# Bounded in-flight row scatters on the GpSimd queue, with the layer-1 lead-in moved later in the layer-0 expert loop

A Trainium2 kernel in raw Bass, reviewed for correctness before it was run.

## The reference

~~~python
import numpy as np
import jax
import jax.numpy as jnp
def _softmax(x, axis=-1):
    return jax.nn.softmax(x, axis=axis)
def _gelu(x):
    return jax.nn.gelu(x, approximate=True)
def _silu(x):
    return jax.nn.silu(x)
def _sigmoid(x):
    return jax.nn.sigmoid(x)
def _layernorm(x, axis=-1, eps=1e-05):
    m = jnp.mean(x, axis=axis, keepdims=True)
    v = jnp.var(x, axis=axis, keepdims=True)
    return (x - m) / jnp.sqrt(v + eps)
def _scatter_add(tgt, idx, src, axis=0):
    return tgt.at[idx].add(src)
def _segment_sum(src, seg, n):
    return jax.ops.segment_sum(src, seg, n)
kernel_name = 'mk_recurrent_d2_jaxref_r8_415e50'
def setup_inputs(seed: int=0):
    np.random.seed(seed)
    _w = jnp.asarray
    def _L0_attn_setup():
        import jax, jax.numpy as jnp
        import numpy as np
        B, S, D = (4, 512, 128)
        def _scan_causal(x_scan, a):
            def step(h, inp):
                a_t, x_t = inp
                h = a_t * h + x_t
                return (h, h)
            h0 = jnp.zeros(x_scan.shape[::2], dtype=x_scan.dtype)
            xs = (jnp.swapaxes(a, 0, 1), jnp.swapaxes(x_scan, 0, 1))
            _, out = jax.lax.scan(step, h0, xs)
            return jnp.swapaxes(out, 0, 1)
        key = jax.random.key(seed)
        ks = jax.random.split(key, 4)
        scale = 1.0 / np.sqrt(D)
        x = jax.random.normal(ks[0], (B, S, D), dtype=jnp.float32)
        Wg = jax.random.normal(ks[1], (D, D), dtype=jnp.float32) * scale
        Wv = jax.random.normal(ks[2], (D, D), dtype=jnp.float32) * scale
        Wd = jax.random.normal(ks[3], (D, D), dtype=jnp.float32) * scale
        bg = jnp.zeros((D,), dtype=jnp.float32)
        bv = jnp.zeros((D,), dtype=jnp.float32)
        bd = jnp.ones((D,), dtype=jnp.float32)
        return {'x': x, 'Wg': Wg, 'bg': bg, 'Wv': Wv, 'bv': bv, 'Wd': Wd, 'bd': bd}
    _L0_attn_in = _L0_attn_setup()
    def _L0_ffn_setup():
        import jax, jax.numpy as jnp
        import numpy as np
        D_MODEL = 128
        FFN_DIM = 256
        NUM_EXPERTS = 8
        NUM_GROUPS = 4
        EXPERTS_PER_GROUP = NUM_EXPERTS // NUM_GROUPS
        TOP_K = 2
        GROUPS_TOP_K = 1
        EPS = 1e-09
        def _topk_normalized(scores, k):
            vals, idx = jax.lax.top_k(scores, k)
            vals = vals / (jnp.sum(vals, axis=-1, keepdims=True) + EPS)
            return (vals, idx)
        key = jax.random.key(seed)
        ks = jax.random.split(key, 6)
        B, S = (2, 128)
        x = jax.random.normal(ks[0], (B, S, D_MODEL), dtype=jnp.float32)
        sd = 0.02
        macro_w = jax.random.normal(ks[1], (D_MODEL, NUM_GROUPS), dtype=jnp.float32) * sd
        micro_w = jax.random.normal(ks[2], (NUM_GROUPS, D_MODEL, EXPERTS_PER_GROUP), dtype=jnp.float32) * sd
        gate_w = jax.random.normal(ks[3], (NUM_EXPERTS, D_MODEL, FFN_DIM), dtype=jnp.float32) * sd
        up_w = jax.random.normal(ks[4], (NUM_EXPERTS, D_MODEL, FFN_DIM), dtype=jnp.float32) * sd
        down_w = jax.random.normal(ks[5], (NUM_EXPERTS, FFN_DIM, D_MODEL), dtype=jnp.float32) * sd
        return {'x': x, 'macro_w': macro_w, 'micro_w': micro_w, 'gate_w': gate_w, 'up_w': up_w, 'down_w': down_w}
    _L0_ffn_in = _L0_ffn_setup()
    def _L1_attn_setup():
        import jax, jax.numpy as jnp
        import numpy as np
        EPS = 1e-06
        CHUNK = 128
        def _feature_map(x):
            return jax.nn.elu(x) + 1.0
        def _linear_attention(q, k, v):
            B, T, D = q.shape
            C = CHUNK
            N = T // C
            qc = q.reshape(B, N, C, D).transpose(1, 0, 2, 3)
            kc = k.reshape(B, N, C, D).transpose(1, 0, 2, 3)
            vc = v.reshape(B, N, C, D).transpose(1, 0, 2, 3)
            mask = jnp.tril(jnp.ones((C, C), bool))
            def step(carry, inp):
                key_sum, kv_sum = carry
                qi, ki, vi = inp
                A = jnp.einsum('bcd,bsd->bcs', qi, ki)
                A = jnp.where(mask, A, 0.0)
                num = jnp.einsum('bcs,bse->bce', A, vi) + jnp.einsum('bcd,bde->bce', qi, kv_sum)
                den = A.sum(-1) + jnp.einsum('bcd,bd->bc', qi, key_sum) + EPS
                out_i = num / den[..., None]
                key_sum = key_sum + ki.sum(1)
                kv_sum = kv_sum + jnp.einsum('bcd,bce->bde', ki, vi)
                return ((key_sum, kv_sum), out_i)
            init = (jnp.zeros((B, D), q.dtype), jnp.zeros((B, D, D), q.dtype))
            (key_sum, kv_sum), out = jax.lax.scan(step, init, (qc, kc, vc))
            out = out.transpose(1, 0, 2, 3).reshape(B, T, D)
            return (out, key_sum, kv_sum)
        def _reference_tuple_inner(chunk, Wq, bq, Wk, bk, Wv, bv, Wo, bo):
            q = _feature_map(chunk @ Wq.T + bq)
            k = _feature_map(chunk @ Wk.T + bk)
            v = chunk @ Wv.T + bv
            attn, key_sum, kv_sum = _linear_attention(q, k, v)
            out = attn @ Wo.T + bo
            return (out, key_sum, kv_sum)
        key = jax.random.key(seed)
        ks = jax.random.split(key, 9)
        B, T, D = (4, 256, 128)
        s = 1.0 / np.sqrt(D)
        f32 = jnp.float32
        return {'chunk': jax.random.normal(ks[0], (B, T, D), f32), 'Wq': jax.random.normal(ks[1], (D, D), f32) * s, 'bq': jnp.zeros((D,), f32), 'Wk': jax.random.normal(ks[2], (D, D), f32) * s, 'bk': jnp.zeros((D,), f32), 'Wv': jax.random.normal(ks[3], (D, D), f32) * s, 'bv': jnp.zeros((D,), f32), 'Wo': jax.random.normal(ks[4], (D, D), f32) * s, 'bo': jnp.zeros((D,), f32)}
    _L1_attn_in = _L1_attn_setup()
    def _L1_ffn_setup():
        import jax, jax.numpy as jnp
        import numpy as np
        DIM = 128
        HIDDEN = 128
        NUM_EXPERTS = 8
        TOP_K = 2
        key = jax.random.key(seed)
        ks = jax.random.split(key, 8)
        std = 0.02
        x = jax.random.normal(ks[0], (2, 128, DIM), dtype=jnp.float32)
        gate_w = jax.random.normal(ks[1], (NUM_EXPERTS, DIM), dtype=jnp.float32) * std
        w1 = jax.random.normal(ks[2], (NUM_EXPERTS, DIM, HIDDEN), dtype=jnp.float32) * std
        w2 = jax.random.normal(ks[3], (NUM_EXPERTS, HIDDEN, DIM), dtype=jnp.float32) * std
        w3 = jax.random.normal(ks[4], (NUM_EXPERTS, DIM, HIDDEN), dtype=jnp.float32) * std
        w1s = jax.random.normal(ks[5], (1, DIM, HIDDEN), dtype=jnp.float32) * std
        w2s = jax.random.normal(ks[6], (1, HIDDEN, DIM), dtype=jnp.float32) * std
        w3s = jax.random.normal(ks[7], (1, DIM, HIDDEN), dtype=jnp.float32) * std
        return {'x': x, 'gate_w': gate_w, 'w1': w1, 'w2': w2, 'w3': w3, 'w1s': w1s, 'w2s': w2s, 'w3s': w3s}
    _L1_ffn_in = _L1_ffn_setup()
    _d = {'L0_attn_x': _L0_attn_in['x'], 'L0_attn_Wg': _L0_attn_in['Wg'], 'L0_attn_bg': _L0_attn_in['bg'], 'L0_attn_Wv': _L0_attn_in['Wv'], 'L0_attn_bv': _L0_attn_in['bv'], 'L0_attn_Wd': _L0_attn_in['Wd'], 'L0_attn_bd': _L0_attn_in['bd'], 'L0_ffn_macro_w': _L0_ffn_in['macro_w'], 'L0_ffn_micro_w': _L0_ffn_in['micro_w'], 'L0_ffn_gate_w': _L0_ffn_in['gate_w'], 'L0_ffn_up_w': _L0_ffn_in['up_w'], 'L0_ffn_down_w': _L0_ffn_in['down_w'], 'L1_attn_Wq': _L1_attn_in['Wq'], 'L1_attn_bq': _L1_attn_in['bq'], 'L1_attn_Wk': _L1_attn_in['Wk'], 'L1_attn_bk': _L1_attn_in['bk'], 'L1_attn_Wv': _L1_attn_in['Wv'], 'L1_attn_bv': _L1_attn_in['bv'], 'L1_attn_Wo': _L1_attn_in['Wo'], 'L1_attn_bo': _L1_attn_in['bo'], 'L1_ffn_gate_w': _L1_ffn_in['gate_w'], 'L1_ffn_w1': _L1_ffn_in['w1'], 'L1_ffn_w2': _L1_ffn_in['w2'], 'L1_ffn_w3': _L1_ffn_in['w3'], 'L1_ffn_w1s': _L1_ffn_in['w1s'], 'L1_ffn_w2s': _L1_ffn_in['w2s'], 'L1_ffn_w3s': _L1_ffn_in['w3s']}
    _x0 = _d['L0_attn_x']
    _d['L0_attn_x'] = jax.random.normal(jax.random.fold_in(jax.random.key(seed), 1), (8, 512, 128), dtype=_x0.dtype)
    del _x0
    return _d
def reference(L0_attn_x, L0_attn_Wg, L0_attn_bg, L0_attn_Wv, L0_attn_bv, L0_attn_Wd, L0_attn_bd, L0_ffn_macro_w, L0_ffn_micro_w, L0_ffn_gate_w, L0_ffn_up_w, L0_ffn_down_w, L1_attn_Wq, L1_attn_bq, L1_attn_Wk, L1_attn_bk, L1_attn_Wv, L1_attn_bv, L1_attn_Wo, L1_attn_bo, L1_ffn_gate_w, L1_ffn_w1, L1_ffn_w2, L1_ffn_w3, L1_ffn_w1s, L1_ffn_w2s, L1_ffn_w3s):
    def _L0_attn_ref(x, Wg, bg, Wv, bv, Wd, bd):
        import jax, jax.numpy as jnp
        import numpy as np
        B, S, D = (4, 512, 128)
        def _scan_causal(x_scan, a):
            def step(h, inp):
                a_t, x_t = inp
                h = a_t * h + x_t
                return (h, h)
            h0 = jnp.zeros(x_scan.shape[::2], dtype=x_scan.dtype)
            xs = (jnp.swapaxes(a, 0, 1), jnp.swapaxes(x_scan, 0, 1))
            _, out = jax.lax.scan(step, h0, xs)
            return jnp.swapaxes(out, 0, 1)
        g = jnp.einsum('bsd,ed->bse', x, Wg) + bg
        v = jnp.einsum('bsd,ed->bse', x, Wv) + bv
        d = jnp.einsum('bsd,ed->bse', x, Wd) + bd
        x_scan = jax.nn.sigmoid(g) * jnp.tanh(v)
        a = 0.001 + 0.998 * jax.nn.sigmoid(d)
        return _scan_causal(x_scan, a)
    def _L0_ffn_ref(x, macro_w, micro_w, gate_w, up_w, down_w):
        import jax, jax.numpy as jnp
        import numpy as np
        D_MODEL = 128
        FFN_DIM = 256
        NUM_EXPERTS = 8
        NUM_GROUPS = 4
        EXPERTS_PER_GROUP = NUM_EXPERTS // NUM_GROUPS
        TOP_K = 2
        GROUPS_TOP_K = 1
        EPS = 1e-09
        def _topk_normalized(scores, k):
            vals, idx = jax.lax.top_k(scores, k)
            vals = vals / (jnp.sum(vals, axis=-1, keepdims=True) + EPS)
            return (vals, idx)
        B, S, D = x.shape
        T = B * S
        xf = x.reshape(T, D)
        macro_scores = jax.nn.sigmoid(xf @ macro_w)
        mv, mi = _topk_normalized(macro_scores, GROUPS_TOP_K)
        macro_full = jnp.sum(jax.nn.one_hot(mi, NUM_GROUPS, dtype=xf.dtype) * mv[..., None], axis=1)
        micro_scores = jax.nn.sigmoid(jnp.einsum('td,gde->tge', xf, micro_w))
        uv, ui = _topk_normalized(micro_scores, TOP_K)
        micro_full = jnp.sum(jax.nn.one_hot(ui, EXPERTS_PER_GROUP, dtype=xf.dtype) * uv[..., None], axis=2)
        w = (macro_full[:, :, None] * micro_full).reshape(T, NUM_EXPERTS)
        gate = jax.nn.silu(jnp.einsum('td,edf->tef', xf, gate_w))
        up = jnp.einsum('td,edf->tef', xf, up_w)
        h = gate * up
        out = jnp.einsum('te,tef,efd->td', w, h, down_w)
        return out.reshape(B, S, D)
    def _L1_attn_ref(chunk, Wq, bq, Wk, bk, Wv, bv, Wo, bo):
        import jax, jax.numpy as jnp
        import numpy as np
        EPS = 1e-06
        CHUNK = 128
        def _feature_map(x):
            return jax.nn.elu(x) + 1.0
        def _linear_attention(q, k, v):
            B, T, D = q.shape
            C = CHUNK
            N = T // C
            qc = q.reshape(B, N, C, D).transpose(1, 0, 2, 3)
            kc = k.reshape(B, N, C, D).transpose(1, 0, 2, 3)
            vc = v.reshape(B, N, C, D).transpose(1, 0, 2, 3)
            mask = jnp.tril(jnp.ones((C, C), bool))
            def step(carry, inp):
                key_sum, kv_sum = carry
                qi, ki, vi = inp
                A = jnp.einsum('bcd,bsd->bcs', qi, ki)
                A = jnp.where(mask, A, 0.0)
                num = jnp.einsum('bcs,bse->bce', A, vi) + jnp.einsum('bcd,bde->bce', qi, kv_sum)
                den = A.sum(-1) + jnp.einsum('bcd,bd->bc', qi, key_sum) + EPS
                out_i = num / den[..., None]
                key_sum = key_sum + ki.sum(1)
                kv_sum = kv_sum + jnp.einsum('bcd,bce->bde', ki, vi)
                return ((key_sum, kv_sum), out_i)
            init = (jnp.zeros((B, D), q.dtype), jnp.zeros((B, D, D), q.dtype))
            (key_sum, kv_sum), out = jax.lax.scan(step, init, (qc, kc, vc))
            out = out.transpose(1, 0, 2, 3).reshape(B, T, D)
            return (out, key_sum, kv_sum)
        def _reference_tuple_inner(chunk, Wq, bq, Wk, bk, Wv, bv, Wo, bo):
            q = _feature_map(chunk @ Wq.T + bq)
            k = _feature_map(chunk @ Wk.T + bk)
            v = chunk @ Wv.T + bv
            attn, key_sum, kv_sum = _linear_attention(q, k, v)
            out = attn @ Wo.T + bo
            return (out, key_sum, kv_sum)
        return _reference_tuple_inner(chunk, Wq, bq, Wk, bk, Wv, bv, Wo, bo)[0]
    def _L1_ffn_ref(x, gate_w, w1, w2, w3, w1s, w2s, w3s):
        import jax, jax.numpy as jnp
        import numpy as np
        DIM = 128
        HIDDEN = 128
        NUM_EXPERTS = 8
        TOP_K = 2
        bs, slen, dim = x.shape
        xt = x.reshape(bs * slen, dim)
        logits = xt @ gate_w.T
        scores = jax.nn.softmax(logits.astype(jnp.float32), axis=1).astype(x.dtype)
        top_scores, sel = jax.lax.top_k(scores, TOP_K)
        sel_flat = sel.reshape(-1)
        order = jnp.argsort(sel_flat, stable=True)
        top_scores_sorted = top_scores.reshape(-1)[order]
        token_idx = order // TOP_K
        eid = sel_flat[order]
        routed_in = xt[token_idx] * top_scores_sorted[:, None]
        out_routed = jnp.zeros_like(routed_in)
        for e in range(NUM_EXPERTS):
            m = (eid == e)[:, None]
            xe = jnp.where(m, routed_in, 0.0)
            h = jax.nn.silu(xe @ w1[e]) * (xe @ w3[e])
            out_routed = out_routed + jnp.where(m, h @ w2[e], 0.0)
        hs = jax.nn.silu(xt @ w1s[0]) * (xt @ w3s[0])
        out = hs @ w2s[0]
        out = out.at[token_idx].add(out_routed)
        return out.reshape(bs, slen, dim)
    x = L0_attn_x
    xn = _layernorm(x, axis=-1)
    s = _L0_attn_ref(xn, L0_attn_Wg, L0_attn_bg, L0_attn_Wv, L0_attn_bv, L0_attn_Wd, L0_attn_bd)
    g = _silu(_L0_ffn_ref(xn, L0_ffn_macro_w, L0_ffn_micro_w, L0_ffn_gate_w, L0_ffn_up_w, L0_ffn_down_w))
    x = x + s * g
    xn = _layernorm(x, axis=-1)
    s = _L1_attn_ref(xn, L1_attn_Wq, L1_attn_bq, L1_attn_Wk, L1_attn_bk, L1_attn_Wv, L1_attn_bv, L1_attn_Wo, L1_attn_bo)
    g = _silu(_L1_ffn_ref(xn, L1_ffn_gate_w, L1_ffn_w1, L1_ffn_w2, L1_ffn_w3, L1_ffn_w1s, L1_ffn_w2s, L1_ffn_w3s))
    x = x + s * g
    return x
_drawn_inputs = setup_inputs
def setup_inputs(seed=0):
    import zlib
    import numpy as np
    out = dict(_drawn_inputs(seed))
    spreads = {'L0_attn_bg': (0.0, 0.8),
     'L0_attn_bv': (0.0, 0.8),
     'L0_attn_bd': (1.0, 0.6),
     'L1_attn_bq': (0.0, 0.8),
     'L1_attn_bk': (0.0, 0.8),
     'L1_attn_bv': (0.0, 0.8),
     'L1_attn_bo': (0.0, 0.8)}
    factors = {'L0_attn_Wg': 8.0,
     'L0_attn_Wv': 8.0,
     'L0_attn_Wd': 8.0,
     'L0_ffn_macro_w': 8.0,
     'L0_ffn_micro_w': 8.0,
     'L0_ffn_gate_w': 8.0,
     'L0_ffn_up_w': 8.0,
     'L0_ffn_down_w': 8.0,
     'L1_attn_Wq': 8.0,
     'L1_attn_Wk': 8.0,
     'L1_attn_Wv': 8.0,
     'L1_attn_Wo': 8.0,
     'L1_ffn_gate_w': 8.0,
     'L1_ffn_w1': 8.0,
     'L1_ffn_w2': 8.0,
     'L1_ffn_w3': 8.0,
     'L1_ffn_w1s': 8.0,
     'L1_ffn_w2s': 8.0,
     'L1_ffn_w3s': 8.0}
    for name, (base, spread) in spreads.items():
        noise = np.random.default_rng([zlib.crc32(name.encode()), seed]).standard_normal(out[name].shape)
        drawn = base * np.exp(spread * noise) if base else spread * noise
        out[name] = jnp.asarray(drawn.astype(out[name].dtype))
    for name, factor in factors.items():
        out[name] = (out[name] * factor).astype(out[name].dtype)
    return out
~~~

## The kernel before

This version passed the check below.

Parts that the change does not touch are left out, as marked.

~~~python
import math
from contextlib import ExitStack
import concourse.bass as bass
from concourse import mybir
ALU = mybir.AluOpType
ACT = mybir.ActivationFunctionType
AX_X = mybir.AxisListType.X
F32 = mybir.dt.float32
I32 = mybir.dt.int32
U32 = mybir.dt.uint32
F32R = mybir.dt.float32r
P = 128
SEQS = 8
TPS = 4
SEQ = TPS * P
TILES = SEQS * TPS
PARTS = 2
PSEQ = (3, 5)
PT = tuple(n * TPS for n in PSEQ)
P0 = (0, PT[0])
GROUPS = 4
EPG = 2
F0 = 256
FULL = PT[0] - GROUPS + 1
FT = TILES + GROUPS - 1
SORTED = FT
ROWS_AT = FULL
Y_FIRST = PT[0] + GROUPS
Y_TILES = (0, Y_FIRST, SORTED)
ZEROED = SORTED + SORTED % 2
STEPS = 11
ROW = P + EPG + 1
HC = EPG * F0 // P
E1 = 8
TOPK1 = 2
PAIRS = E1 // 2
W13 = 2 * E1 * P
W13S = W13 + 2 * P
UNITS = E1 + 1
SLOTS = 2 * UNITS
GU0 = EPG * F0
D0 = HC * P
NR = GROUPS + GROUPS * EPG
T_GY = (20, 24)
T_TURN = 24
XN_BANKS = (6, 5, 4, 6, 5, 6, 5, 6)
PLACE_BANKS = (3, 7)
ON_DVE = (1, 2)
LATE = 2
TURN_AFTER = (2, 4)
WARM = 8
REC_BANKS = (SEQS - LATE) * (6,) + LATE * (5,)
BANKS = (0, 1, 7)
CHUNK = TPS // 2
SCORE_BANKS = (6, 6, 4, 4)
SCORES_AT = (0, 0, 2, 2)
MASKED_AT = (1, 1, 3, 3)
FIRST_SCORES_AT = (5, 5, 6, 6)
FIRST_MASKED_AT = (6, 6, 7, 7)
KEYS_AT, STATE_AT = 3, 6
FIRST_KEYS_AT, FIRST_STATE_AT = 6, 8
KEY_BANKS = (2,) + (SEQS - 1) * (5,)
RING = 3
AHEAD = 3
LAST_DOWN_BANK = 3
SPLIT_AT = 2
LN_EPS = 1e-5
TOPK_EPS = 1e-9
ATT_EPS = 1e-6
MAGIC = float(1 << 23)
C_ID, C_LOWER, C_CAUSAL, C_ONES = (i * P for i in range(4))
C_FALL = C_CAUSAL + SEQ
C_TILE = C_FALL + E1
C_BEFORE = C_TILE + FT
CONSTS = C_BEFORE + E1 * E1
def gated_recurrent_moe_two_layers(
    nc, x, consts, router0, attn0_w, attn0_b, gate_up0, down0,
    attn1_w, attn1_b, wo1, bo1, w13, w2, out,
):
    ctx = ExitStack()
    with ctx:
        def sb(name, shape, dt=F32):
            return ctx.enter_context(nc.sbuf_tensor(name, shape, dt))
        def sem(name):
            return ctx.enter_context(nc.semaphore(name))
        sorted_rows = nc.dram_tensor("sorted_rows", [ZEROED * P, ROW], F32, kind="Internal").ap()
        home_y = nc.dram_tensor("home_y", [(TILES + SORTED) * P + 1, P], F32, kind="Internal").ap()
        x_t = x.rearrange("b (t p) d -> b p t d", p=P)
        out_t = out.rearrange("b (t p) d -> b p t d", p=P)
        rows_t = sorted_rows.rearrange("(n p) c -> p n c", p=P)
        y_t = home_y[1:TILES * P + 1].rearrange("(b t p) d -> b p t d", p=P, t=TPS)
        score_rows = nc.dram_tensor("score_rows", [2, TPS * E1, P], F32, kind="Internal").ap()
        ps = ctx.enter_context(nc.psum_tensor("ps", [P, 8, 512], F32))
        cst = sb("cst", [P, CONSTS])
        ident = cst[:, C_ID:C_ID + P]
        lower = cst[:, C_LOWER:C_LOWER + P]
        ones = cst[:, C_ONES:C_ONES + P]
        fall = cst[:, C_FALL:C_FALL + E1]
        r0 = sb("r0", [P, NR])
        a0w = sb("a0w", [P, 3 * P])
        a0b = sb("a0b", [P, 3])
        a0bh = sb("a0bh", [P, 3])
        w0d = sb("w0d", [P, GROUPS * D0])
        a1w = sb("a1w", [P, 3 * P])
        a1b = sb("a1b", [P, 3])
        a1bn = sb("a1bn", [P, 2])
        wo = sb("wo", [P, P])
        bo = sb("bo", [P, P])
        w2s = sb("w2s", [P, (E1 + 1) * P])
        vg_w = sb("vg_w", [P, P + E1])
        bv_wo = sb("bv_wo", [P, P])
        bv_cols = sb("bv_cols", [P, P])
        minus_half = sb("minus_half", [P, TPS])
        zero_rows = sb("zero_rows", [P, 2 * ROW])
        warm = sb("warm", [P, 1])
        xa = sb("xa", [P, TILES, P])
        xnT = sb("xnT", [P, SEQS * SEQ])
        sorted_sb = sb("sorted_sb", [P, ROWS_AT + TILES, ROW])
        rows = sorted_sb[:, ROWS_AT:ROWS_AT + TILES, :]
        slot = sb("slot", [P, TILES], U32)
        home = sb("home", [P, SORTED], U32)
        home_f = sb("home_f", [P, SORTED])
        away = sb("away", [P, SORTED])
        place_no = sb("place_no", [P, 1])
        group = sb("group", [1, SORTED], I32)
        sT = sb("sT", [P, TILES, P])
        ya = xnT[:, :].rearrange("p (t d) -> p t d", d=P)
        st = sb("st", [P, TILES, 6])
        mv = sb("mv", [P, TILES, 2])
        var = sb("var", [P, TILES])
        rstd = sb("rstd", [P, TILES])
        most = max(PT)
        nmr = sb("nmr", [P, TILES])
        half = sb("half", [P, 1])
        th_r = sb("th_r", [P, most, NR])
        sc_r = sb("sc_r", [P, most, NR])
        best = sb("best", [P, most])
        best_e = sb("best_e", [P, most])
        mfac = sb("mfac", [P, most])
        ohg = sb("ohg", [P, most, GROUPS])
        cum = sb("cum", [P, GROUPS, most])
        tot = sb("tot", [P, 2 * GROUPS])
        ntile = sb("ntile", [P, GROUPS])
        ends = sb("ends", [P, GROUPS])
        base = sb("base", [P, GROUPS])
        limit = sb("limit", [P, GROUPS])
        jump = sb("jump", [P, GROUPS])
        left = sb("left", [P, GROUPS])
        mixed = sb("mixed", [P, GROUPS])
        steps = sb("steps", [P, STEPS])
        step_by = sb("step_by", [1, STEPS])
        where = sb("where", [P, GROUPS, most])
        beyond = sb("beyond", [P, GROUPS, most])
        slot_f = sb("slot_f", [P, most])
        group_f = sb("group_f", [1, SORTED])
        past = sb("past", [P, SORTED, STEPS])
        usum = sb("usum", [P, most, GROUPS])
        uw = sb("uw", [P, most, GROUPS, EPG])
        tg = sb("tg", [P, 2, SEQ])
        tv = sb("tv", [P, 2, SEQ])
        sx_round = sb("sx_round", [P, 2, P], F32R)
        sx_rest = sb("sx_rest", [P, 2, P], F32R)
        dummy = sb("first_act", [P, 2])
        gy = sb("gy", [P, SEQ])
        st1 = sb("st1", [P, TPS, 6])
        mv1 = sb("mv1", [P, TPS, 2])
        var1 = sb("var1", [P, TPS])
        rstd1 = sb("rstd1", [P, TPS])
        nmr1 = sb("nmr1", [P, TPS])
        xn1 = sb("xn1", [P, TPS, P])
        xn1T = sb("xn1T", [P, SEQ])
        exp_qk, relu_qk = tg, tv
        qT = sb("qT", [P, SEQ])
        kT = sb("kT", [P, SEQ])
        vo = sb("vo", [P, 2, TPS, P + 1])
        lg = sb("lg", [P, TPS, E1])
        e1 = sb("e1", [P, TPS, E1])
        pr = sb("pr", [P, TPS, E1])
        ahead = sb("ahead", [P, TPS, E1, E1])
        rank = sb("rank", [P, TPS, E1])
        rm = sb("rm", [P, TPS])
        rs = sb("rs", [P, TPS])
        score = sb("score", [P, E1, TPS])
        scoreT = sb("scoreT", [TPS * E1, P])
        den = sb("den", [P, TPS])
        key_rows = sb("key_rows", [P, CHUNK, P])
        state = sb("state", [P, P + 1])
        s1 = sb("s1", [P, TPS, P])
        gf = sb("gf", [P, SEQ])
        xc0_round = sb("xc0_round", [P, SEQ], F32R)
        xc0_rest = sb("xc0_rest", [P, SEQ], F32R)
        def in_one_place(earlier, last):
            def size(buffers):
                return sum(-(-4 * math.prod(shape[1:]) // 32) * 32 for _, shape, _ in buffers)
            short = max(map(size, earlier)) - size(last)
            if short > 0:
                last = last + [(last[0][0] + "_rest", [P, short // 4], F32)]
            old = []
            for buffers in earlier:
                with ExitStack() as place:
                    old += [place.enter_context(nc.sbuf_tensor(*b)) for b in buffers]
            new = [sb(*b) for b in last]
            return old + (new[:-1] if short > 0 else new)
        w0_raw, w0_rest = in_one_place([[("w0_raw", [P, GROUPS * 2 * GU0], F32)]], [("w0_rest", [P, GROUPS * 2 * GU0], F32R)])
        at, w0_round = in_one_place(
            [[("at", [P, TPS, SEQ], F32)]], [("w0_round", [P, GROUPS * 2 * GU0], F32R)])
        w13_raw, w13_rest = in_one_place([[("w13_raw", [P, W13S], F32)]], [("w13_rest", [P, W13S], F32R)])
        sg0, xc1_round, xc1_rest = in_one_place(
            [[("sg0", [P, 2, 512], F32)]], [("xc1_round", [P, SEQ], F32R), ("xc1_rest", [P, SEQ], F32R)])
        xc_round, xc_rest = (xc0_round, xc1_round), (xc0_rest, xc1_rest)
        td, scan, w13_round, of = in_one_place(
            [[("td", [P, 2, SEQ], F32), ("scan", [P, 2, SEQ], F32)]],
            [("w13_round", [P, W13S], F32R), ("of", [P, SEQ], F32)])
        h0, h0T, gu = in_one_place(
            [[("h0", [P, 2, 512], F32), ("h0T", [P, 2, 512], F32)]], [("gu", [P, RING, 2, SEQ], F32)])
        HALF_E = E1 // 2 * SEQ
        spread = ((sorted_sb[:, 0:Y_FIRST, :].rearrange("p n c -> p (n c)")[:, 0:HALF_E], w0_raw[:, 0:HALF_E]),
                  (w0_raw[:, HALF_E:2 * HALF_E], w0d[:, 0:HALF_E]))
        names = """dummy_set warm ident_in consts_in attn0_in attn1_in experts0_in down0_in experts1_in zeroed zero_tile pool_const
            chain vars rstd_at rstds normed_act normed_dve turned xnT_ready routed scored
            counted placed tot_out slots_ready group_ready bias0_ready bias1_ready
            rec_mm rec_act rec_keep rec_x rec_scan rec_turned rec_out fused fused_out
            w0_rounded w0_split f_turned f_xT f_xr f_gate f_up f_sg f_h f_hT f_hTs f_down f_y
            c_gy c_var c_rstd c_xn c_turned c_xT c_round c_rest w13_split c_q c_k c_relu c_expq c_qkT
            c_v c_lg c_lgm c_exp c_scores c_scoreT c_scoreT_out c_a c_at c_keys c_keys_out c_state c_state_out c_num c_s1
            homes m_gu m_free m_sg m_h m_y m_gf m_gfT m_of m_xo score_stored""".split()
        s = {n: sem(n) for n in names}
        x_in = [sem(f"x_in{q}") for q in range(SEQS)]
        sorted_in = [sem(f"sorted_in{h}") for h in range(PARTS)]
        y_home = [sem(f"y_home{h}") for h in range(PARTS)]
        spread_in = [sem(f"spread_in{i}") for i in range(2)]
        gathered = [sem(f"gathered{q}") for q in range(SEQS)]
        o_stored = sem("o_stored")
        def wait(eng, name, value):
            if not (isinstance(value, int) and value <= 0):
                eng.wait_ge(s[name] if isinstance(name, str) else name, value)
        scattered = [sem(f"scattered{h}") for h in range(PARTS)]
        def part_of(q):
            return 0 if q < PSEQ[0] else 1
        def normed_by(eng, q):
            if q in ON_DVE:
                eng.wait_ge(s["normed_dve"], ON_DVE.index(q) + 1)
            else:
                eng.wait_ge(s["normed_act"], q + 1 - sum(d < q for d in ON_DVE))
        def seq_of(tiles, q):
            return tiles[:, bass.ds(q * TPS, TPS), :]
        def tile_at(tiles, n):
            return tiles[:, bass.ds(n, 1), :].rearrange("p o c -> p (o c)")
        block = ctx.enter_context(nc.Block())
        @block.sync
        def _(sp):
            def load_x(q):
                sp.dma_start(xa[:, TPS * q:TPS * (q + 1), :], x_t[q]).then_inc(x_in[q], 16)
            load_x(0)
            load_x(1)
            sp.dma_start(ident, consts[:, C_ID:C_ID + P]).then_inc(s["ident_in"], 16)
            sp.dma_start(r0[:, :], router0).then_inc(s["ident_in"], 16)
            load_x(2)
            load_x(3)
            sp.dma_start(cst[:, C_LOWER:CONSTS], consts[:, C_LOWER:CONSTS]).then_inc(s["consts_in"], 16)
            load_x(4)
            sp.dma_start(a0w[:, :], attn0_w).then_inc(s["attn0_in"], 16)
            sp.dma_start(a0b[:, :], attn0_b).then_inc(s["attn0_in"], 16)
            load_x(5)
            load_x(6)
            load_x(7)
            sp.wait_ge(s["zero_tile"], 1)
            sp.dma_start(sorted_rows.rearrange("(p n r) c -> p n (r c)", p=P, r=2),
                         zero_rows[:, :].unsqueeze(1).broadcast_to([P, ZEROED // 2, 2 * ROW])).then_inc(s["zeroed"], 16)
            for to, src in ((a1w, attn1_w), (a1b, attn1_b), (wo, wo1), (bo, bo1)):
                sp.dma_start(to[:, :], src).then_inc(s["attn1_in"], 16)
            sp.dma_start(w0_raw[:, :], gate_up0).then_inc(s["experts0_in"], 16)
            sp.dma_start(w0d[:, :], down0).then_inc(s["down0_in"], 16)
            sp.dma_start(vg_w[:, P:P + E1], w13[:, W13S:]).then_inc(s["experts1_in"], 16)
            sp.dma_start(w13_raw[:, :], w13[:, 0:W13S]).then_inc(s["experts1_in"], 16)
            sp.dma_start(w2s[:, :], w2).then_inc(s["experts1_in"], 16)
            for h, n in enumerate((slice(0, FULL), slice(FULL, SORTED))):
                sp.wait_ge(scattered[h], 16 * PT[h])
                sp.dma_start(sorted_sb[:, n, :], rows_t[:, n, :]).then_inc(sorted_in[h], 16)
            def load_y(b):
                for h in range(part_of(b) + 1):
                    sp.wait_ge(y_home[h], 16 * (Y_TILES[h + 1] - Y_TILES[h]))
                sp.dma_start(seq_of(ya, b), y_t[b]).then_inc(gathered[b], 16)
            def store_scores(k):
                sp.wait_ge(s["c_scoreT_out"], k + 1)
                sp.dma_start(score_rows[k % 2], scoreT[:, :]).then_inc(s["score_stored"], 16)
                sp.wait_ge(s["score_stored"], 16 * (k + 1))
            def spread_scores(k, half):
                rows_of = score_rows[k % 2].rearrange("r p -> (r p)")[half * HALF_E:(half + 1) * HALF_E]
                sp.dma_start(spread[k % 2][half], rows_of.unsqueeze(0).broadcast_to([P, HALF_E])).then_inc(spread_in[half], 16)
            def store_out(j, part=slice(0, TPS)):
                sp.dma_start(out_t[j][:, part, :], xa[:, TPS * j + part.start:TPS * j + part.stop, :]).then_inc(o_stored, 16)
            for b in range(PSEQ[0]):
                load_y(b)
            store_scores(0)
            spread_scores(0, 0)
            sp.wait_ge(s["f_down"], SORTED)
            spread_scores(0, 1)
            load_y(PSEQ[0])
            for j in range(SEQS):
                if j > 0:
                    sp.wait_ge(s["m_xo"], j)
                    store_out(j - 1)
                if j + 1 < SEQS:
                    store_scores(j + 1)
                    if j > 0:
                        sp.wait_ge(s["m_free"], SLOTS * j)
                    spread_scores(j + 1, 0)
                    spread_scores(j + 1, 1)
                if j == 0:
                    for b in range(PSEQ[0] + 1, SEQS):
                        load_y(b)
            for i in range(2):
                sp.wait_ge(s["m_xo"], SEQS + i)
                store_out(SEQS - 1, slice(2 * i, 2 * i + 2))
            sp.wait_ge(o_stored, 16 * (SEQS + 1))
        @block.gpsimd
        def _(pool):
            pool.memset(minus_half[:, :], -0.5).then_inc(s["pool_const"], 1)
            pool.memset(zero_rows[:, :], 0.0).then_inc(s["zero_tile"], 1)
            pool.memset(vo[:, :, :, P:P + 1], 1.0).then_inc(s["pool_const"], 1)
            pool.memset(half[:, :], 0.5).then_inc(s["pool_const"], 1)
            pool.memset(step_by[:, :], float(D0)).then_inc(s["pool_const"], 1)
            pool.wait_ge(s["pool_const"], 4)
            pool.memset(step_by[:, GROUPS - 1:2 * GROUPS:GROUPS], float(D0 * (1 - GROUPS))).then_inc(s["pool_const"], 1)
            for q in range(SEQS):
                pool.wait_ge(s["vars"], q + 1)
                part = slice(q * TPS, (q + 1) * TPS)
                pool.tensor_tensor(rstd[:, part], var[:, part], minus_half[:, :], ALU.pow).then_inc(s["rstd_at"], 1)
                pool.wait_ge(s["rstd_at"], q + 1)
                pool.tensor_tensor(nmr[:, part], nmr[:, part], rstd[:, part], ALU.mult).then_inc(s["rstds"], 1)
            pool.wait_ge(s["zeroed"], 16)
            def scatter(h):
                pool.wait_ge(s["slots_ready"], h + 1)
                for q in range(PSEQ[0]) if h == 0 else (SEQS - 1,):
                    normed_by(pool, q)
                for t in range(P0[h], P0[h] + PT[h]):
                    pool.indirect_dma_start(
                        sorted_rows, bass.IndirectOffsetOnAxis(ap=slot[:, t:t + 1], axis=0),
                        rows[:, t, :], None).then_inc(scattered[h], 16)
            scatter(0)
            scatter(1)
            def bring_home(n):
                pool.wait_ge(s["homes"], 1 if n < FULL else PARTS)
                pool.wait_ge(s["f_y"], n + 1)
                pool.indirect_dma_start(
                    home_y, bass.IndirectOffsetOnAxis(ap=home[:, n:n + 1], axis=0),
                    sorted_sb[:, n, 0:P], None).then_inc(y_home[0 if n < Y_FIRST else 1], 16)
            def split_w13(i):
                p, rest = divmod(i, 2)
                c = slice(4 * P * p, min(4 * P * (p + 1), W13S))
                if rest:
                    pool.wait_ge(s["w13_split"], 2 * p + 1)
                    pool.tensor_tensor(w13_rest[:, c], w13_raw[:, c], w13_round[:, c].bitcast(F32),
                                       ALU.subtract).then_inc(s["w13_split"], 1)
                else:
                    pool.tensor_copy(w13_round[:, c], w13_raw[:, c]).then_inc(s["w13_split"], 1)
            def scales(k):
                pool.wait_ge(s["c_var"], k + 1)
                wait(pool, "c_xn", k)
                pool.tensor_tensor(rstd1[:, :], var1[:, :], minus_half[:, 0:TPS], ALU.pow).then_inc(s["c_rstd"], 1)
                pool.wait_ge(s["c_rstd"], 2 * k + 1)
                pool.tensor_tensor(nmr1[:, :], nmr1[:, :], rstd1[:, :], ALU.mult).then_inc(s["c_rstd"], 1)
            def rest_of(k):
                pool.wait_ge(s["c_round"], k + 1)
                wait(pool, "m_gu", SLOTS * (k - 1))
                pool.tensor_tensor(xc_rest[k % 2][:, :], xn1T[:, :], xc_round[k % 2][:, :].bitcast(F32),
                                   ALU.subtract).then_inc(s["c_rest"], 1)
            def query_or_key(k, i):
                pool.wait_ge(s["c_expq"], k + 1)
                wait(pool, "c_a", TPS * k)
                wait(pool, ("c_num", "c_keys")[i], k)
                pool.tensor_tensor((qT, kT)[i][:, :], relu_qk[:, i, :], exp_qk[:, i, :], ALU.add).then_inc(s["c_qkT"], 1)
            def hidden1(j, e):
                pool.wait_ge(s["m_sg"], UNITS * j + e + 1)
                pool.wait_ge(s["m_free"], SLOTS * j + 2 * e + 2)
                pool.tensor_tensor(gu[:, e % RING, 1, :], gu[:, e % RING, 0, :], gu[:, e % RING, 1, :],
                                   ALU.mult).then_inc(s["m_h"], 1)
            def result1(j):
                pool.wait_ge(s["m_of"], j + 1)
                pool.tensor_tensor(seq_of(xa, j), of[:, :].rearrange("p (t d) -> p t d", d=P), seq_of(xa, j),
                                   ALU.add).then_inc(s["m_xo"], 1)
            pool.wait_ge(s["rec_turned"], SEQS)
            pool.wait_ge(s["rec_scan"], SEQS)
            pool.wait_ge(s["experts1_in"], 16 * 3)
            for n in range(SORTED):
                if n == T_GY[0] + 1:
                    scales(0)
                if n == T_TURN - 1:
                    rest_of(0)
                if n == T_GY[1] + 4:
                    scales(1)
                bring_home(n)
                if SPLIT_AT <= n < SPLIT_AT + 2 * (PAIRS + 1):
                    split_w13(n - SPLIT_AT)
            query_or_key(0, 0)
            query_or_key(0, 1)
            for j in range(SEQS):
                hidden1(j, 1)
                if 0 < j < SEQS - 1:
                    query_or_key(j + 1, 1)
                hidden1(j, 2)
                if j + 1 < SEQS:
                    rest_of(j + 1)
                hidden1(j, 3)
                if j + 2 < SEQS:
                    scales(j + 2)
                if j == 0:
                    query_or_key(1, 1)
                hidden1(j, 4)
                if 0 < j < SEQS - 1:
                    query_or_key(j + 1, 0)
                if j > 0:
                    result1(j - 1)
                hidden1(j, 5)
                if j == 0:
                    query_or_key(1, 0)
                hidden1(j, 6)
                hidden1(j, 7)
                hidden1(j, 8)
        @block.scalar
        def _(act):
            act.wait_ge(s["dummy_set"], 1)
            nc.scalar.activation(dummy[:, 1:2], dummy[:, 0:1], ACT.Silu).then_inc(s["warm"], 1)
            def normalise(q):
                act.wait_ge(s["rstds"], q + 1)
                for t in range(TPS * q, TPS * (q + 1)):
                    last = nc.scalar.activation(rows[:, t, 0:P], xa[:, t, :], ACT.Identity, bias=nmr[:, t:t + 1],
                                                scale=rstd[:, t:t + 1])
                last.then_inc(s["normed_act"], 1)
            def xnT_out(q):
                act.wait_ge(s["turned"], q + 1)
                nc.scalar.copy(xnT[:, q * SEQ:(q + 1) * SEQ], ps[:, XN_BANKS[q], :]).then_inc(s["xnT_ready"], 1)
            def router_tanh(h):
                act.wait_ge(s["routed"], sum(PSEQ[:h + 1]))
                wait(act, "counted", h)
                nc.scalar.activation(th_r[:, 0:PT[h], :], ps[:, 7, 0:PT[h] * NR].rearrange("p (t r) -> p t r", r=NR),
                                     ACT.Tanh, scale=0.5).then_inc(s["scored"], 1)
            def rec_tanh(q):
                par = q % 2
                act.wait_ge(s["rec_mm"], q + 1)
                wait(act, "rec_scan", q - 1)
                nc.scalar.activation(td[:, par, :], ps[:, 3 * par + 2, :], ACT.Tanh, bias=a0bh[:, 2:3],
                                     scale=0.5).then_inc(s["rec_keep"], 1)
                nc.scalar.activation(tg[:, par, :], ps[:, 3 * par, :], ACT.Tanh, bias=a0bh[:, 0:1], scale=0.5)
                nc.scalar.activation(tv[:, par, :], ps[:, 3 * par + 1, :], ACT.Tanh,
                                     bias=a0b[:, 1:2]).then_inc(s["rec_act"], 1)
                act.wait_ge(s["rec_keep"], 2 * q + 1)
                nc.scalar.activation(td[:, par, :], td[:, par, :], ACT.Identity, bias=half[:, 0:1],
                                     scale=0.499).then_inc(s["rec_keep"], 1)
            def rec_out(q):
                act.wait_ge(s["rec_turned"], q + 1)
                nc.scalar.copy(seq_of(sT, q), ps[:, REC_BANKS[q], :].rearrange("p (t d) -> p t d", d=P)).then_inc(s["rec_out"], 1)
            def round_w0(g):
                c = slice(2 * GU0 * g, 2 * GU0 * (g + 1))
                nc.scalar.copy(w0_round[:, c], w0_raw[:, c]).then_inc(s["w0_rounded"], 1)
            act.wait_ge(s["pool_const"], 5)
            normalise(0)
            xnT_out(0)
            xnT_out(1)
            xnT_out(2)
            router_tanh(0)
            normalise(3)
            normalise(4)
            xnT_out(3)
            normalise(5)
            xnT_out(4)
            normalise(6)
            xnT_out(5)
            normalise(7)
            act.wait_ge(s["bias0_ready"], 1)
            rec_tanh(0)
            xnT_out(6)
            xnT_out(7)
            router_tanh(1)
            act.wait_ge(s["experts0_in"], 16)
            round_w0(0)
            rec_tanh(1)
            round_w0(1)
            rec_tanh(2)
            rec_out(0)
            round_w0(2)
            rec_tanh(3)
            rec_out(1)
            round_w0(3)
            for q in range(4, SEQS - 1):
                rec_tanh(q)
                rec_out(q - 2)
            def sxT_out(n, par):
                act.wait_ge(s["f_turned"], n + 1)
                nc.scalar.copy(sx_round[:, par, :], ps[:, 7, 0:P]).then_inc(s["f_xT"], 1)
            def gate_silu(n, par):
                act.wait_ge(s["f_gate"], n + 1)
                wait(act, "f_h", n - 1)
                nc.scalar.activation(sg0[:, par, :], ps[:, par, :], ACT.Silu).then_inc(s["f_sg"], 1)
            def h0T_late(n):
                act.wait_ge(s["f_hT"], n + 1)
                nc.scalar.copy(h0T[:, n % 2, :], ps[:, 4, :]).then_inc(s["f_hTs"], 1)
            def result_late(n):
                act.wait_ge(s["f_down"], n + 1)
                bank = LAST_DOWN_BANK if n == SORTED - 1 else 6
                nc.scalar.copy(sorted_sb[:, n, 0:P], ps[:, bank, 0:P]).then_inc(s["f_y"], 1)
            def late_slot(n):
                gate_silu(n, n % 2)
                if n + 1 < SORTED:
                    sxT_out(n + 1, 1 - n % 2)
                if n > 0:
                    h0T_late(n - 1)
                if n > 1:
                    result_late(n - 2)
            def gy_silu(k):
                act.wait_ge(gathered[k], 16)
                wait(act, "c_var", k)
                nc.scalar.activation(gy[:, :].rearrange("p (t d) -> p t d", d=P), seq_of(ya, k), ACT.Silu).then_inc(s["c_gy"], 1)
            def normalised(k):
                act.wait_ge(s["c_rstd"], 2 * (k + 1))
                wait(act, "c_turned", k)
                for t in range(TPS):
                    last = nc.scalar.activation(xn1[:, t, :], xa[:, TPS * k + t, :], ACT.Identity, bias=nmr1[:, t:t + 1],
                                                scale=rstd1[:, t:t + 1])
                last.then_inc(s["c_xn"], 1)
            def xn1T_out(k, bank):
# ... lines 523 to 569 left out
            for n in range(SORTED):
                late_slot(n)
                for i in range(LATE):
                    if n == TURN_AFTER[i]:
                        rec_out(SEQS - LATE + i)
                if n == T_GY[0]:
                    act.wait_ge(s["bias1_ready"], 1)
                if n == T_GY[0]:
                    gy_silu(0)
                if n == T_GY[1]:
                    gy_silu(1)
                if n == T_TURN - 1:
                    normalised(0)
                if n == T_TURN:
                    xn1T_out(0, 5)
                    round_of(0)
                if n == T_TURN + 3:
                    softmax_exp(0)
                if n == T_TURN + 4:
                    relu(0, 0, 5)
                if n == T_TURN + 5:
                    relu(0, 1, 5)
                if n == T_TURN + 6:
                    normalised(1)
                if n == T_TURN + 7:
                    scoreT_out(0, 5)
            h0T_late(SORTED - 1)
# ... lines 597 to 649 left out
        def _(pe):
# ... lines 651 to 658 left out
            def route(q):
# ... lines 660 to 662 left out
                for t in range(TPS * q, TPS * (q + 1)):
                    c = (t - P0[h]) * NR
                    last = pe.matmul(ps[:, 7, c:c + NR], xnT[:, t * P:(t + 1) * P], r0[:, :], start=True, stop=True)
                last.then_inc(s["routed"], 1)
            def place(h):
# ... lines 668 to 670 left out
                pe.wait_ge(s["scored"], h + 1)
                pe.matmul(ps[:, PLACE_BANKS[h], 0:GROUPS], lower, cum[:, :, PT[h] - 1], start=True, stop=True)
                pe.matmul(ps[:, PLACE_BANKS[h], GROUPS:2 * GROUPS], ones, cum[:, :, PT[h] - 1], start=True, stop=True).then_inc(s["placed"], 1)
            def rec_project(q):
                par = q % 2
# ... lines 676 to 862 left out
            for n in range(1, SORTED):
                if n == FULL - 1:
                    pe.wait_ge(s["group_ready"], PARTS)
                    pe.wait_ge(sorted_in[1], 16)
                if n == T_TURN:
                    pe.wait_ge(s["experts1_in"], 16 * 3)
                if n == 1:
# ... lines 870 to 873 left out
                for i in range(LATE):
                    if n == TURN_AFTER[i]:
                        rec_turn(SEQS - LATE + i)
                if n == T_TURN:
                    turn_xn1(0, 5)
                if n == T_TURN + 1:
                    pe.wait_ge(s["c_round"], 1)
                    values(0, 0, 5)
                if n == T_TURN + 2:
                    pe.wait_ge(s["c_lg"], 1)
                    values(0, 1, 5)
                if n == T_TURN + 3:
                    pe.wait_ge(s["c_lg"], 2)
                    query(0, 5)
                if n == T_TURN + 5:
                    pe.wait_ge(s["c_relu"], 1)
                    key(0, 5)
                if n == T_TURN + 6:
                    pe.wait_ge(s["c_relu"], 2)
                    turn_scores(0, 5)
# ... lines 894 to 966 left out
        def _(dve):
# ... lines 968 to 998 left out
            def groups(h):
                n = PT[h]
                to_groups = [P, n, GROUPS]
                sc, oh, macro = sc_r[:, 0:n, :], ohg[:, 0:n, :], sc_r[:, 0:n, 0:GROUPS]
# ... lines 1003 to 1012 left out
            def usable(h):
                n = PT[h]
                micro = sc_r[:, 0:n, GROUPS:NR].rearrange("p t (g e) -> p t g e", e=EPG)
                us, mf, b = usum[:, 0:n, :], mfac[:, 0:n], best[:, 0:n]
# ... lines 1017 to 1022 left out
            def weights_of_groups(h):
                n = PT[h]
                micro = sc_r[:, 0:n, GROUPS:NR].rearrange("p t (g e) -> p t g e", e=EPG)
                us = usum[:, 0:n, :]
                link(nc.vector.tensor_tensor(us, us, mfac[:, 0:n].unsqueeze(2).broadcast_to([P, n, GROUPS]), ALU.mult))
                link(nc.vector.tensor_tensor(us, us, ohg[:, 0:n, :], ALU.mult))
                link(nc.vector.tensor_tensor(uw[:, 0:n, :, :], micro,
                                             us.unsqueeze(3).broadcast_to([P, n, GROUPS, EPG]), ALU.mult))
                nc.vector.tensor_reduce(rows[:, P0[h]:P0[h] + n, P:P + EPG], uw[:, 0:n, :, :].rearrange("p t g e -> p t e g"),
                                        AX_X, ALU.add)
            def counts(h):
# ... lines 1034 to 1069 left out
            def slots(h):
                n = PT[h]
                to = [P, GROUPS, n]
                w, b = where[:, :, 0:n], beyond[:, :, 0:n]
# ... lines 1074 to 1078 left out
                link(nc.vector.tensor_reduce(slot_f[:, 0:n], w.rearrange("p g t -> p t g"), AX_X, ALU.add))
                nc.vector.tensor_copy(slot[:, P0[h]:P0[h] + n], slot_f[:, 0:n]).then_inc(s["slots_ready"], 1)
            def groups_of_tiles(first, stop, bounds, weights):
                n = stop - first
# ... lines 1083 to 1228 left out
            for n in range(SORTED):
# ... lines 1230 to 1239 left out
                for k in range(2):
                    if n == T_GY[k] + 1:
                        gated(k)
                        added(k)
                    if n == T_GY[k] + 1 + 3 * k:
                        stats1(k)
                    if n == T_GY[k] + 2 + 3 * k:
                        variances(k)
                if n == T_TURN + 1:
                    values_out(0, 0, 5)
                if n == T_TURN + 2:
                    values_out(0, 1, 5)
                    below_max(0)
                if n == T_TURN + 3:
                    ranks(0)
                if n == T_TURN + 5:
                    scored(0)
            def masked(j, sr):
# ... lines 1258 to 1352 left out
def kernel(**inputs):
# ... lines 1354 to 1377 left out
    arrays = {
# ... lines 1379 to 1388 left out
        "bo1": np.tile(f["L1_attn_bo"], (P, 1)),
# ... lines 1390 to 1394 left out
    for name, a in arrays.items():
        a = np.ascontiguousarray(a)
        named[f"in_{name}"] = a
        args.append(nc.dram_tensor(f"in_{name}", a.shape, mb.dt.from_np(a.dtype), kind="ExternalInput").ap())
    args.append(nc.dram_tensor("out_x", arrays["x"].shape, mb.dt.from_np(arrays["x"].dtype), kind="ExternalOutput").ap())
# ... lines 1400 to 1403 left out
~~~

## The change

The change limits how many indirect row scatters are outstanding on the GpSimd queue. Before issuing scatter `i`, the queue waits until all but `IN_FLIGHT` (2) of the scatters, counting the one about to go out, have been counted on `scattered[h]`. The first layer-1 steps (`T_GY`, `T_TURN`) move three expert tiles later, so that the gathered layer-0 results have more time to arrive. The arithmetic and buffers are unchanged.

~~~diff
--- before.py
+++ after.py
@@ -40,10 +40,10 @@
 SLOTS = 2 * UNITS
 GU0 = EPG * F0
 D0 = HC * P
 NR = GROUPS + GROUPS * EPG
-T_GY = (20, 24)
-T_TURN = 24
+T_GY = (23, 27)
+T_TURN = 27
 XN_BANKS = (6, 5, 4, 6, 5, 6, 5, 6)
 PLACE_BANKS = (3, 7)
 ON_DVE = (1, 2)
 LATE = 2
@@ -62,8 +62,9 @@
 KEY_BANKS = (2,) + (SEQS - 1) * (5,)
 RING = 3
 AHEAD = 3
 LAST_DOWN_BANK = 3
+IN_FLIGHT = 2
 SPLIT_AT = 2
 LN_EPS = 1e-5
 TOPK_EPS = 1e-9
 ATT_EPS = 1e-6
@@ -333,9 +334,10 @@
             def scatter(h):
                 pool.wait_ge(s["slots_ready"], h + 1)
                 for q in range(PSEQ[0]) if h == 0 else (SEQS - 1,):
                     normed_by(pool, q)
-                for t in range(P0[h], P0[h] + PT[h]):
+                for i, t in enumerate(range(P0[h], P0[h] + PT[h])):
+                    wait(pool, scattered[h], 16 * (i + 1 - IN_FLIGHT))
                     pool.indirect_dma_start(
                         sorted_rows, bass.IndirectOffsetOnAxis(ap=slot[:, t:t + 1], axis=0),
                         rows[:, t, :], None).then_inc(scattered[h], 16)
             scatter(0)
~~~

## The check

The check is the build for the chip, then a run in the instruction-level simulator with its race detector on. The run must end, and the outputs must be finite and agree with the reference within bounds. The ways it can end:

A. it passes
B. a data race: two accesses to the same memory (SBUF, PSUM or DRAM) that nothing orders, a PSUM bank conflict among them
C. a semaphore race: a wait that different increments can meet, or an increment or clear that is not ordered with a wait and can change what the wait sees
D. deadlock or hang: instructions wait on each other for ever, whether the build finds the cycle, the simulator stops, or the run times out
E. NaN or inf turns up in an output or on the way
F. wrong values: finite, but they differ from the reference by more than the check allows
G. a read of memory that was never written or still holds another tile's data, or an access out of bounds
H. the build refuses the kernel: no space, an operand or instruction that the hardware rules do not allow, or a check of the builder such as low-precision accumulation
I. the chip stops the program with an error

## The review, before the run

**Least trusted: the new wait in `scatter`.** The line is `wait(pool, scattered[h], 16 * (i + 1 - IN_FLIGHT))`.
- For i = 0 and 1 the value is -16 and 0, so the helper skips the wait.
- At i = 2 it waits for 16 with scatters 0 and 1 both issued, so up to 32 can arrive.
- In general it waits for 16·(i-1) while 16·i can arrive. For i ≥ 3 the preceding wait guarantees a count of only 16·(i-2), so scatters i-2 and i-1 may both still be open.

Both open scatters increment the same semaphore, and nothing orders their completions. At i = 2 the count 16 can come from scatter 0, from scatter 1, or from part of each. The Trainium skill's "DMA: Bandwidth & Descriptors" page says a DMA's sixteen increments come from engines that finish independently. It warns that a wait below the total of two DMAs sharing a semaphore can pass before the earlier one has landed, and advises one semaphore per in-flight slot. Issuing both from one queue does not fix the order.

This happens 10 times for h = 0 (i = 2..11) and 18 times for h = 1 (i = 2..19).

The old code had no such wait. Its only consumer shown is `sp.wait_ge(scattered[h], 16 * PT[h])`, which asks for the full 192 or 320 that can ever arrive. Much of the rest of the kernel keeps the same discipline. `x_in`, `gathered`, `sorted_in` and `y_home` are split per sequence or part, and `experts1_in` is waited at its full 48 in the lines shown. A window of two would be unambiguous with two semaphores used alternately; a window of one would be unambiguous on a single one.

No data depends on the early wait. The scatter source rows are overwritten only after the full-count wait on SP, and scatter destinations and overlap are no worse than before. So values should stay right, and a failure would be a report about the semaphore itself.

**Deadlock in `scatter`.** The awaited increments come from DMAs already issued, and the threshold never exceeds 16·i. All `rstds` work precedes `scatter(0)` on this queue. Safe, only slower.

**Shifted slots, upper bound.** The loops run up to n = 34. The latest shown steps are:
- ACT `T_TURN + 7` = 34 (`scoreT_out(0, 5)`)
- PE `T_TURN + 6` = 33
- DVE 32 (`variances(1)` and `scored(0)`)
- Pool `T_GY[1] + 4` = 31

Every step still executes; ACT has no slot to spare.

**Cross-engine waits after the shift.** All engines move by three.
- `gy_silu(0)` at 23 needs `gathered[0]`, which needs `y_home[0]` from tiles 0..15, brought home earlier on Pool.
- `scales(0)` runs on Pool at 24 and feeds `normalised(0)` on ACT at 26.
- `rest_of(0)` on Pool at 26 waits for `round_of(0)` on ACT at 27, which needs no later `bring_home`.
- `scales(1)` on Pool at 31 waits for `variances(1)` on DVE at 32, the same one-slot lead as before.
- No cycle found.

**PSUM bank 5.** `turn_scores` writes it at PE slot 33 and ACT drains it at slot 34. `gate_silu(34)` now precedes that drain, so its signal no longer covers it. `h0T_late(SORTED - 1)` still follows the drain on ACT, and presumably gates the last down projection. A later bank-5 writer after that point would remain ordered. The omitted tail leaves a small doubt here.

**Reused SBUF.** `spread_scores(0, 0)` still follows `load_y(0..2)` and `c_scoreT_out`. `spread_scores(0, 1)` still follows `f_down` at 35. `gy` is still protected by `wait(act, "c_var", k)`.

**Build, shapes, numerics.** The helper accepts a semaphore object. No operand, dtype or address changes, and zeroing still precedes the scatters through `zeroed`. Safe.

Passing depends on the detector treating scatters of one software queue as completing in order.

Chances: A 25%, B 5%, C 62%, D 3%, E 1%, F 1%, G 1%, H 1%, I 1%.

Forecast: C.

## The result

The version failed with a semaphore race.

~~~text
SemaphoreRace: Pool (I-221) waits for semaphore $214 scattered0 >= 16, which can be met by Pool (I-215) (incremented it to 16) and also by Pool (I-218) (incremented it to 32): on hardware the wait may pass after either.
~~~

## The repair

A later version passed the same check. Against the failing version:

~~~diff
--- before.py
+++ after.py
@@ -57,19 +57,19 @@
 MASKED_AT = (1, 1, 3, 3)
 FIRST_SCORES_AT = (5, 5, 6, 6)
 FIRST_MASKED_AT = (6, 6, 7, 7)
 KEYS_AT, STATE_AT = 3, 6
 FIRST_KEYS_AT, FIRST_STATE_AT = 6, 8
 KEY_BANKS = (2,) + (SEQS - 1) * (5,)
 RING = 3
 AHEAD = 3
 LAST_DOWN_BANK = 3
-IN_FLIGHT = 2
+LANES = 2
 SPLIT_AT = 2
 LN_EPS = 1e-5
 TOPK_EPS = 1e-9
 ATT_EPS = 1e-6
 MAGIC = float(1 << 23)
 C_ID, C_LOWER, C_CAUSAL, C_ONES = (i * P for i in range(4))
 C_FALL = C_CAUSAL + SEQ
 C_TILE = C_FALL + E1
 C_BEFORE = C_TILE + FT
@@ -229,19 +229,25 @@
         x_in = [sem(f"x_in{q}") for q in range(SEQS)]
         sorted_in = [sem(f"sorted_in{h}") for h in range(PARTS)]
         y_home = [sem(f"y_home{h}") for h in range(PARTS)]
         spread_in = [sem(f"spread_in{i}") for i in range(2)]
         gathered = [sem(f"gathered{q}") for q in range(SEQS)]
         o_stored = sem("o_stored")
         def wait(eng, name, value):
             if not (isinstance(value, int) and value <= 0):
                 eng.wait_ge(s[name] if isinstance(name, str) else name, value)
-        scattered = [sem(f"scattered{h}") for h in range(PARTS)]
+        scattered = [[sem(f"scattered{h}_{i}") for i in range(LANES)] for h in range(PARTS)]
+        def lane_free(eng, lanes, i):
+            wait(eng, lanes[i % LANES], 16 * (i // LANES))
+            return lanes[i % LANES]
+        def landed(eng, lanes, n):
+            for i, lane in enumerate(lanes):
+                wait(eng, lane, 16 * ((n - i + LANES - 1) // LANES))
         def part_of(q):
             return 0 if q < PSEQ[0] else 1
         def normed_by(eng, q):
             if q in ON_DVE:
                 eng.wait_ge(s["normed_dve"], ON_DVE.index(q) + 1)
             else:
                 eng.wait_ge(s["normed_act"], q + 1 - sum(d < q for d in ON_DVE))
         def seq_of(tiles, q):
             return tiles[:, bass.ds(q * TPS, TPS), :]
@@ -270,19 +276,19 @@
                          zero_rows[:, :].unsqueeze(1).broadcast_to([P, ZEROED // 2, 2 * ROW])).then_inc(s["zeroed"], 16)
             for to, src in ((a1w, attn1_w), (a1b, attn1_b), (wo, wo1), (bo, bo1)):
                 sp.dma_start(to[:, :], src).then_inc(s["attn1_in"], 16)
             sp.dma_start(w0_raw[:, :], gate_up0).then_inc(s["experts0_in"], 16)
             sp.dma_start(w0d[:, :], down0).then_inc(s["down0_in"], 16)
             sp.dma_start(vg_w[:, P:P + E1], w13[:, W13S:]).then_inc(s["experts1_in"], 16)
             sp.dma_start(w13_raw[:, :], w13[:, 0:W13S]).then_inc(s["experts1_in"], 16)
             sp.dma_start(w2s[:, :], w2).then_inc(s["experts1_in"], 16)
             for h, n in enumerate((slice(0, FULL), slice(FULL, SORTED))):
-                sp.wait_ge(scattered[h], 16 * PT[h])
+                landed(sp, scattered[h], PT[h])
                 sp.dma_start(sorted_sb[:, n, :], rows_t[:, n, :]).then_inc(sorted_in[h], 16)
             def load_y(b):
                 for h in range(part_of(b) + 1):
                     sp.wait_ge(y_home[h], 16 * (Y_TILES[h + 1] - Y_TILES[h]))
                 sp.dma_start(seq_of(ya, b), y_t[b]).then_inc(gathered[b], 16)
             def store_scores(k):
                 sp.wait_ge(s["c_scoreT_out"], k + 1)
                 sp.dma_start(score_rows[k % 2], scoreT[:, :]).then_inc(s["score_stored"], 16)
                 sp.wait_ge(s["score_stored"], 16 * (k + 1))
@@ -330,22 +336,22 @@
                 pool.tensor_tensor(rstd[:, part], var[:, part], minus_half[:, :], ALU.pow).then_inc(s["rstd_at"], 1)
                 pool.wait_ge(s["rstd_at"], q + 1)
                 pool.tensor_tensor(nmr[:, part], nmr[:, part], rstd[:, part], ALU.mult).then_inc(s["rstds"], 1)
             pool.wait_ge(s["zeroed"], 16)
             def scatter(h):
                 pool.wait_ge(s["slots_ready"], h + 1)
                 for q in range(PSEQ[0]) if h == 0 else (SEQS - 1,):
                     normed_by(pool, q)
                 for i, t in enumerate(range(P0[h], P0[h] + PT[h])):
-                    wait(pool, scattered[h], 16 * (i + 1 - IN_FLIGHT))
+                    lane = lane_free(pool, scattered[h], i)
                     pool.indirect_dma_start(
                         sorted_rows, bass.IndirectOffsetOnAxis(ap=slot[:, t:t + 1], axis=0),
-                        rows[:, t, :], None).then_inc(scattered[h], 16)
+                        rows[:, t, :], None).then_inc(lane, 16)
             scatter(0)
             scatter(1)
             def bring_home(n):
                 pool.wait_ge(s["homes"], 1 if n < FULL else PARTS)
                 pool.wait_ge(s["f_y"], n + 1)
                 pool.indirect_dma_start(
                     home_y, bass.IndirectOffsetOnAxis(ap=home[:, n:n + 1], axis=0),
                     sorted_sb[:, n, 0:P], None).then_inc(y_home[0 if n < Y_FIRST else 1], 16)
             def split_w13(i):
~~~

## Why

**The fault.** The changed `scatter` adds `wait(pool, scattered[h], 16 * (i + 1 - IN_FLIGHT))` while every scatter of a part still ends with `.then_inc(scattered[h], 16)`. Two scatters may be open at once, and both raise the same semaphore.

Trace `scatter(0)`:
- At i = 0 the value is -16 and at i = 1 it is 0. The helper `wait` skips both, so two scatters go out with nothing between them.
- At i = 2 the value is 16 · (2 + 1 - 2) = 16. By then the issued scatters can raise the semaphore to 32.
- Nothing orders the completions of those two scatters. The count 16 may come from the first, from the second, or from parts of both.

The message reports this ambiguity between the two increments. The wait for `scattered0 >= 16` occurs only at i = 2. The increments to 16 and to 32 are, by count, those of i = 0 and i = 1, so I-215 and I-218 are those two scatters, and I-221 is the wait of the third trip. The tool objects because either increment can satisfy the wait.

The arithmetic repeats on later trips. At trip i the wait asks for 16·(i-1) while 16·i can arrive. That gives ten such waits for part 0 (i = 2 to 11) and eighteen for part 1 (i = 2 to 19). The tool printed one of them.

The wait on the sync queue, `sp.wait_ge(scattered[h], 16 * PT[h])`, was never ambiguous. It asks for the full total, 192 or 320, which is reached only when every scatter of the part has counted.

**The repair.** Three pieces remove the fault together:
- `scattered` becomes `LANES` = 2 semaphores per part.
- The scatter increments `lane` instead of the shared semaphore.
- `lane_free` waits for `16 * (i // LANES)` on lane `i % LANES`.

At trip i exactly i // 2 scatters have been issued on that lane, so the threshold is everything the lane can hold at that moment. At i = 2 it asks lane 0 for 16, and only the scatter of i = 0 has used lane 0. The scatter of i = 1 counts on lane 1 and cannot meet this wait. Each lane has at most one open scatter at a time, so within a part the limit of two in flight is kept and is now real.

`landed` follows from the split. For 12 scatters it asks each lane for 96, and for 20 it asks each for 160, which are the full totals. The sync queue no longer has a single semaphore to wait on. It does not cure a fault of its own.

This is a cure: the wait now means that a particular scatter has landed. Renaming `IN_FLIGHT` to `LANES` has no effect by itself. `T_GY` and `T_TURN` keep their new values in the repaired version, which passed, so the shift of the layer-1 steps did not cause the failure.

**Not settled.** Whether the two scatters really finish out of order in any run is not shown. A window of one on a single semaphore, and the shifted schedule with no window at all, were not run.

## On a chip

On a chip the wait can pass before the earlier scatter has landed. Where parts of two open scatters make up the count, a third can go out beside them, so the limit of two in flight is not guaranteed. This rests on the Trainium skill, "DMA: Bandwidth & Descriptors", which says that two DMAs sharing a semaphore can fill each other's count. Wrong values are unlikely from the lines shown, since `sp` waits for the full total before it reads `sorted_rows` or overwrites the source rows; no chip run is shown.

## The review in hindsight

The review was right in letter and cause. The deciding step was to set the threshold beside what could already have arrived: "At i = 2 it waits for 16 with scatters 0 and 1 both issued, so up to 32 can arrive." Those are the numbers of the tool's message. It also separated this wait from the full-total wait on the sync queue, and it named the alternating pair of semaphores that the repair uses.

One statement is true but incomplete. "scatters i-2 and i-1 may both still be open" names the two latest scatters. A count on a shared semaphore identifies no scatter, so an older one may be open as well. This does not alter the forecast.

## What to carry to other kernels

When a change adds a throttle to a stream of DMAs, compare each wait's threshold with the total that all DMAs which may have been issued by then, on any queue, can add to that semaphore. If the total is larger, check whether different completions can meet the wait, which is possible even when all the DMAs come from one queue. Give each in-flight slot its own semaphore and wait for everything issued on that slot; then split the final wait into one full total per slot.
